# Gated cross-attention, softmax attention and a ternary-weight feed-forward over 64 sequences

A Trainium2 kernel in raw Bass, and a series of changes to it. Each change is traced through the code, then its result is given.

The kernel handles 64 batches as 16 groups of four. A first phase is software-pipelined by `turn`, which works on a new group `n`, a middle group `m`, an old group `z` and two trailing groups, `y` (its rows are quantised) and `w` (its rows are stored to `rows_q`). Each compute engine has its own `turn`, and counting semaphores alone order them: `Banks` deals the stages of `STAGES` over eight PSUM banks in rotation, `full[k]` hands a bank from the tensor engine to its reader, and `clear[k]` hands it back. For row quantisation `x3` is normalised into `fn` (`f_n`), its largest magnitude per row becomes a scale (`f_am`, `f_sc`), the scalar engine scales and rounds into `fr` (`f_r`), and the pool writes `fq` (`f_q`). After `phase1` a second phase reads those rows back through the ternary feed-forward weights.

## The inputs

The reference program's inputs, by name, type and shape:

~~~text
x: float32 [64, 128, 256]
ctx_1024: float32 [64, 128, 256]
L0_xattn_igate_w: float32 [4, 768]
L0_xattn_igate_b: float32 [4]
L0_xattn_fgate_w: float32 [4, 768]
L0_xattn_fgate_b: float32 [4]
L0_xattn_out_w: float32 [256]
L0_ffn_weight: float32 [256, 256]
L1_xattn_Wq: float32 [256, 256]
L1_xattn_Wkv: float32 [256, 512]
L1_ffn_w_gate: float32 [1024, 256]
L1_ffn_w_up: float32 [1024, 256]
L1_ffn_w_down: float32 [256, 1024]
~~~

## The kernel

This version passes the check below. Parts that the changes do not touch are left out, as marked.

~~~python
from contextlib import ExitStack
import concourse.bass as bass
from concourse import mybir
P = 128
B = 64
E = 256
NH = 4
DH = E // NH
EC = E // P
GB = 4
NG = B // GB
INNER = 1024
IC = INNER // P
AUG = DH + 1
VG = E + 2 * NH + NH
BANKS = 8
SUM_BANK = (5, 0, 1, 5)
LN_EPS = 1e-5
NORM_EPS = 1e-8
Q_EPS = 1e-5
ROUND = 12582912.0
ALU = mybir.AluOpType
ACT = mybir.ActivationFunctionType
AX = mybir.AxisListType
# ... lines 25 to 27 left out
STAGES = ("GA", "T1", "F0", "DX", "MB", "QK", "T2", "SC", "UA", "WT", "UB", "O", "TQ", "VG", "TT")
NEW, MID, OLD = {"TQ", "TT", "VG"}, {"GA", "DX", "MB", "QK", "UA", "UB"}, {"T1", "F0", "T2", "SC", "WT", "O"}
USES = {"UA": 2, "UB": 2, "TT": 2, "GA": 1, "MB": 1}
def uses(groups):
    return [(s, i) for s in STAGES if any(s in g for g in groups) for i in range(USES.get(s, GB))]
FIRST, SECOND, BODY, NEXT, LAST = (uses(g) for g in ((NEW,), (NEW, MID), (NEW, MID, OLD), (MID, OLD), (OLD,)))
ROUNDS = len(BODY) // BANKS
assert len(BODY) % BANKS == 0
def half(b):
    return ("UA" if b < GB // 2 else "UB"), b % (GB // 2)
class Banks:
    def __init__(self, order, start, before):
        count = [sum(1 for i in range(start) if i % BANKS == k) for k in range(BANKS)]
        self.at = {}
        for i, use in enumerate(order):
            k = (start + i) % BANKS
            count[k] += 1
            self.at[use] = (k, count[k] + before)
    def __call__(self, stage, i=0):
        return self.at[(stage, i)]
def build(nc, x, ctx_in, ig_w, ig_b, fg_w, fg_b, out_w, w0, wq, wkv, w_gate, w_up, w_down, out):
    rows_q = nc.dram_tensor("rows_q", [B, P, E], BF16, kind="Internal").ap()
    with ExitStack() as ctx:
        def sb(name, shape, dt=F32):
            return ctx.enter_context(nc.sbuf_tensor(name, shape, dt))
        def sem(name):
            return ctx.enter_context(nc.semaphore(name))
        ps = [ctx.enter_context(nc.psum_tensor(f"bank{k}", [P, 512], F32)) for k in range(BANKS)]
# ... lines 56 to 64 left out
        magic = sb("magic", [P, 1])
        zero = sb("zero", [P, 4])
        WX = sb("WX", [P, EC, VG])
        WGQ = sb("WGQ", [P, EC, 2 * NH])
        gate_bias = sb("gate_bias", [P, 2 * NH])
        GT = sb("GT", [P, EC, E])
        W0T = sb("W0T", [P, EC, E])
        WGU = sb("WGU", [P, EC, 2, INNER], BF16)
        WD = sb("WD", [P, IC, E], BF16)
# ... lines 74 to 107 left out
        D = sb("D", [P, GB, NH, P])
        C = sb("C", [P, GB, NH, P])
        us = sb("us", [P, GB, NH, AUG])
        usq = sb("usq", [P, GB, NH, DH])
        hvar = sb("hvar", [P, 16])
        hsum = sb("hsum", [P, 16])
        hn = sb("hn", [P, 16])
        he = sb("he", [P, 16])
        hv = sb("hv", [P, 16])
        hr = sb("hr", [P, 16])
        hh = sb("hh", [P, GB, E])
        x1 = sb("x1", [P, GB, E])
        x2 = sb("x2", [P, GB, E])
        x3 = sb("x3", [P, GB, E])
        nrm = sb("nrm", [P, GB, E])
        x1T = sb("x1T", [P, GB, E])
        x2T = sb("x2T", [P, GB, E])
        shift = sb("shift", [P, GB])
        negmax = sb("negmax", [P, GB])
        esum = sb("esum", [P, GB])
        einv = sb("einv", [P, GB])
        ew = sb("ew", [P, GB, P])
        ewT = sb("ewT", [P, GB, P])
        st = [sb(f"st{i}", [P, GB, 6]) for i in range(4)]
        mv = [sb(f"mv{i}", [P, GB, 2]) for i in range(4)]
        ve = [sb(f"ve{i}", [P, GB]) for i in range(4)]
        rs = [sb(f"rs{i}", [P, GB]) for i in range(4)]
        def flat(t):
            names = " ".join("abc"[:len(t.shape) - 1])
            return t[tuple(slice(None) for _ in t.shape)].rearrange(f"p {names} -> p ({names})")
        def rows(t, n, dt=F32):
            return flat(t).bitcast(dt).rearrange("p (r n) -> p r n", n=n) if dt != F32 else \
                flat(t).rearrange("p (r n) -> p r n", n=n)
# ... lines 141 to 149 left out
        wprep = sem("wprep")
        wpe = sem("wpe")
        sums = sem("sums")
        turned = sem("turned")
        wcopy = sem("wcopy")
        tern = sem("tern")
        ready = sem("ready")
        x_in = [sem(f"x_in{p}") for p in range(2)]
        c_in = [sem(f"c_in{p}") for p in range(2)]
        x_out = sem("x_out")
        stats = [sem(f"stats{i}") for i in range(4)]
        aggr = [sem(f"aggr{i}") for i in range(4)]
        veps = [sem(f"veps{i}") for i in range(4)]
        rstd = [sem(f"rstd{i}") for i in range(4)]
        qn_ready = sem("qn_ready")
        shift_ready = sem("shift_ready")
        mean_rstd = sem("mean_rstd")
        nrm_ready = [sem(f"nrm_ready{i}") for i in range(2)]
        d_exp = sem("d_exp")
        d_cut = sem("d_cut")
        u_copied = sem("u_copied")
        hstep = sem("hstep")
        h_var = sem("h_var")
        h_rstd = sem("h_rstd")
        h_out = sem("h_out")
        h_scaled = sem("h_scaled")
        hchain = sem("hchain")
        x1_ready = sem("x1_ready")
        x2_ready = sem("x2_ready")
        x3_ready = sem("x3_ready")
        vaug_ready = sem("vaug_ready")
        gstep = sem("gstep")
# ... lines 182 to 194 left out
        FB = 4
        fx = [xg[:, 0, :, :], xg[:, 1, :, :], cg[:, 0, :, :], cg[:, 1, :, :]]
        fn = raw[:, 0:GB, :]
        fr = raw[:, GB:2 * GB, :]
        famax = sb("famax", [P, FB])
# ... lines 200 to 214 left out
        hback = sb("hback", [P, FB])
        fo = [x3, x1]
        f_in = [sem(f"f_in{p}") for p in range(4)]
        f_out = [sem(f"f_out{p}") for p in range(2)]
        f_n = sem("f_n")
        f_am = sem("f_am")
        f_sc = sem("f_sc")
        f_r = sem("f_r")
        f_q = sem("f_q")
        q_out = sem("q_out")
# ... lines 225 to 238 left out
        def hold(name, eng, semaphore, value):
            eng.wait_ge(semaphore, value)
            eng.sem_inc(held[name], 1)
        block = ctx.enter_context(nc.Block())
        def grp(t, g):
            return t[bass.ds(g * GB, GB), :, :].rearrange("b s e -> s b e")
# ... lines 245 to 257 left out
        def feed_forward(eng, turn):
            turn(0, 0, True, False)
            with eng.Fori(0, NG // 4 - 1) as j:
                for p in range(4):
                    turn(4 * j + p + 1, (p + 1) % 4, False, False)
            for g in range(NG - 3, NG):
                turn(g, g % 4, False, g == NG - 1)
        @block.sync
        def _(sp):
# ... lines 267 to 280 left out
            def store(g):
                sp.wait_ge(x3_ready, GB * g + GB)
                sp.dma_start(grp(out, g), x3[:, :, :]).then_inc(x_out, 16)
            def load(g, p):
                sp.wait_ge(vaug_ready, GB * (g - 1))
                sp.dma_start(cg[:, p, :, :], grp(ctx_in, g)).then_inc(c_in[p], 16)
            def load_x(g, p):
                sp.wait_ge(x1_ready, g - 1)
                sp.dma_start(xg[:, p, :, :], grp(x, g)).then_inc(x_in[p], 16)
# ... lines 290 to 318 left out
            def turn(g, p, first, last):
                if not first and not (isinstance(g, int) and g + 3 >= NG):
                    q = (p + 3) % 4
                    sp.dma_start(fq[:, q, :, :], grp(rows_q, g + 3)).then_inc(f_in[q], 16)
                    sp.dma_start(fx[q], grp(out, g + 3)).then_inc(f_in[q], 16)
                sp.wait_ge(fclear[7], FB * g + FB + 1)
                sp.dma_start(grp(out, g), fo[p % 2][:, :, :]).then_inc(f_out[p % 2], 16)
# ... lines 326 to 329 left out
        def _(pe):
# ... lines 331 to 345 left out
            def total(n):
                pe.wait_ge(wprep, 2 + n)
                pe.matmul(ps[SUM_BANK[n]][:, 0:1], ones[:, :], part_abs[:, n:n + 1],
                          start=True, stop=True).then_inc(sums, 1)
# ... lines 350 to 372 left out
            def turn(bank, n, m, z, y, w, p):
                q = 1 - p
                def open_(stage, i=0):
                    k, value = bank(stage, i)
                    pe.wait_ge(clear[k], value)
                    return ps[k]
                def shut(mm, stage, i=0):
                    mm.then_inc(full[bank(stage, i)[0]], 1)
                def moved(stage, i=0):
                    k, value = bank(stage, i)
                    pe.wait_ge(clear[k], value + 1)
                for stage in STAGES:
# ... lines 385 to 409 left out
                    if stage == "TQ":
                        for b in range(GB):
                            o = open_("TQ", b)
                            pe.wait_ge(qn_ready, GB * n + b + 1)
                            if b == 0:
                                pe.wait_ge(c_in[p], 8 * (n - p) + 16)
# ... lines 416 to 505 left out
            def quant_t(i, s, g, p):
                if s == 0:
                    pe.wait_ge(f_in[p], 8 * (g - p) + 32)
                pe.wait_ge(fclear[bTq], i + 1)
                for c in range(EC):
                    mm = pe.transpose(psh[bTq][:, c * P:(c + 1) * P], fq[:, p, s, c * P:(c + 1) * P], ident_h[:, :])
                mm.then_inc(ffull[bTq], 1)
            def gate_up(i, s):
                pe.wait_ge(fclear[bTq], i + 2)
                for half in range(2):
                    for which, k in ((0, bG[half]), (1, bU[half])):
                        pe.wait_ge(fclear[k], i + 1)
                        for c in range(EC):
                            mm = pe.matmul(ps[k][:, :], fqT[:, s % 2, c, :],
                                           WGU[:, c, which, half * 512:(half + 1) * 512],
                                           start=(c == 0), stop=(c == EC - 1))
                        mm.then_inc(ffull[k], 1)
            def product_rows(i, s):
                pe.wait_ge(f_hq, i + 1)
                for half in range(2):
                    k = bH[half]
                    pe.wait_ge(fclear[k], i + 1)
                    for c in range(4):
                        cc = 4 * half + c
                        mm = pe.transpose(psh[k][:, c * P:(c + 1) * P], fhq[:, s % 2, cc * P:(cc + 1) * P], ident_h[:, :])
                    mm.then_inc(ffull[k], 1)
            def down(i, s):
                pe.wait_ge(fclear[bO], i + 1)
                for cc in range(IC):
                    if cc % 4 == 0:
                        pe.wait_ge(fclear[bH[cc // 4]], i + 2)
                    mm = pe.matmul(ps[bO][:, 0:E], fhT[:, s % 2, cc * P:(cc + 1) * P], WD[:, cc, :],
                                   start=(cc == 0), stop=(cc == IC - 1))
                mm.then_inc(ffull[bO], 1)
            quant_t(0, 0, 0, 0)
            def ffn_turn(g, p, first, last):
                for s in range(FB):
                    i = FB * g + s
                    gate_up(i, s)
                    if s < FB - 1:
                        quant_t(i + 1, s + 1, g, p)
                    elif not last:
                        quant_t(i + 1, 0, g + 1, (p + 1) % 4)
                    if s > 1 or not first:
                        product_rows(i - 2, s + 2)
                    if s > 2 or not first:
                        down(i - 3, s + 1)
            feed_forward(pe, ffn_turn)
# ... lines 554 to 559 left out
        def _(act):
            act.preload_act_table_set("natural_log_exp_and_others")
            act.wait_ge(wpe, 1)
            for c in range(EC):
                act.activation(WGQ[:, c, :], ps[0][:, 8 * c:8 * c + 8], ACT.Copy, scale=8.0)
                a = act.activation(WX[:, c, E:E + 8], ps[0][:, 16 + 8 * c:24 + 8 * c], ACT.Copy)
            a.then_inc(wcopy, 1)
            act.wait_ge(wpe, 2)
            act.activation(gate_bias[:, :], ps[1][:, 0:8], ACT.Copy)
            act.activation(head_scale[:, :], ps[1][:, 128:128 + E], ACT.Copy, bias=1.0).then_inc(wcopy, 1)
            for w in range(2):
                act.wait_ge(wpe, 3 + w)
# ... lines 572 to 574 left out
            act.activation(GT[:, :, :], ps[4][:, :].rearrange("p (c n) -> p c n", c=2), ACT.Copy,
                           scale=1.0 / 16.0).then_inc(wcopy, 1)
            pb = [ps[6][:, :].bitcast(BF16), ps[7][:, :].bitcast(BF16)]
            done = 0
# ... lines 579 to 583 left out
                    act.activation(dst, pb[c % 2][:, 0:(E if n in (0, 3) else INNER)], ACT.Copy).then_inc(wcopy, 1)
            act.wait_ge(wcopy, 19)
            act.sem_inc(ready, 1)
            def turn(bank, n, m, z, y, w, p):
                q = 1 - p
                def filled(stage, i=0):
                    k, value = bank(stage, i)
                    act.wait_ge(full[k], value)
                    return ps[k], clear[k]
                def scale_row(b):
                    if b == 0:
                        act.wait_ge(f_sc, 3 * y + 3)
                        act.wait_ge(f_q, y + 1)
                    act.activation(fr[:, b, :], fn[:, b, :], ACT.Identity, scale=fs127[:, b:b + 1],
                                   bias=magic[:, 0:1]).then_inc(f_r, 1)
                def store_rows():
                    act.wait_ge(f_q, w + 2)
                    act.dma_start(grp(rows_q, w), fq[:, 3, :, :]).then_inc(q_out, 16)
                for stage in STAGES:
                    if (stage, 0) not in bank.at:
                        continue
                    if stage == "T2" and w is not None:
                        store_rows()
                    if stage == "GA":
                        o, done = filled("GA")
                        act.activation(ncs[:, :], o[0:96, P:2 * P], ACT.Copy)
                        act.activation(am[:, 0, :], o[0:96, 0:P], ACT.Copy).then_inc(done, 1)
                    if stage in ("T1", "T2"):
                        for b in range(GB):
                            o, done = filled(stage, b)
                            act.activation((x1T if stage == "T1" else x2T)[:, b, :], o[:, 0:E], ACT.Copy).then_inc(done, 1)
                    if stage == "MB":
                        o, done = filled("MB")
                        act.activation(thr[q][:, :], o[:, 0:16], ACT.Exp).then_inc(done, 1)
                    if stage == "DX":
                        for b in range(GB):
                            o, done = filled("DX", b)
                            act.activation(D[:, b, :, :], o[:, :].rearrange("p (h s) -> p h s", h=NH),
                                           ACT.Exp).then_inc(done, 1)
                    if stage == "SC":
                        for b in range(GB):
                            o, done = filled("SC", b)
                            act.wait_ge(maxed, GB * z + b + 1)
                            act.activation(ew[:, b, :], o[:, 0:P], ACT.Exp, bias=negmax[:, b:b + 1],
                                           accum_out=esum[:, b:b + 1]).then_inc(done, 1)
                    if stage == "TQ":
                        act.wait_ge(shift_ready, n + 1)
                        for b in range(GB):
                            act.activation(qn[:, b, :], xg[:, p, b, :], ACT.Identity, scale=rs[0][:, b:b + 1],
                                           bias=shift[:, b:b + 1]).then_inc(qn_ready, 1)
                        for b in range(GB):
                            o, done = filled("TQ", b)
                            act.activation(qcT[p][:, :, b, :], o[:, :].rearrange("p (c s) -> p c s", c=4),
                                           ACT.Copy).then_inc(done, 1)
                    if stage in ("UA", "UB"):
                        for b in range(GB):
                            if half(b)[0] != stage:
                                continue
                            o, done = filled(*half(b))
                            v = o[:, 0:NH * AUG].rearrange("p (h d) -> p h d", h=NH)
                            act.activation(us[:, b, :, :], v, ACT.Copy)
                            act.activation(usq[:, b, :, :], v[:, :, 0:DH], ACT.Square).then_inc(done, 1)
                    if stage == "WT":
                        for b in range(GB):
                            o, done = filled("WT", b)
# ... lines 649 to 652 left out
                            act.activation(keyT[p][:, r, :], o[:, :], ACT.Copy).then_inc(done, 1)
                        k, value = bank("TT", EC - 1)
                        act.wait_ge(clear[k], value + 1)
                        act.sem_inc(key_ready, 1)
                    if stage == "VG":
                        for b in range(GB):
                            o, done = filled("VG", b)
                            act.activation(vg[p][:, b, :], o[:, 0:VG], ACT.Copy).then_inc(done, 1)
                            if y is not None:
                                scale_row(b)
                        act.wait_ge(gstep, 4 * n + 3)
                        act.activation(gexp[:, :, :], gabs[:, :, :], ACT.Exp, scale=-1.0).then_inc(g_exp, 1)
                        act.wait_ge(g_exp, n + 1)
                        act.activation(glog[:, :, :], gexp[:, :, :], ACT.Ln, bias=1.0).then_inc(g_log, 1)
                if w is not None and z is None:
                    store_rows()
                if y is not None and n is None:
                    for b in range(GB):
                        scale_row(b)
            schedule(act, turn)
            act.sem_inc(phase1, 1)
            act.wait_ge(phase1, 2)
            def filled2(k, i):
                act.wait_ge(ffull[k], i + 1)
            def quantised_t(i, s):
                filled2(0, i)
                act.activation(fqT[:, s % 2, :, :], ps[0][:, :].bitcast(BF16)[:, 0:E].rearrange("p (c t) -> p c t", c=EC),
                               ACT.Copy).then_inc(fclear[0], 1)
            def silu(i, s, g, p):
                if s == 0:
                    act.wait_ge(f_back, g + 1)
                for half in range(2):
                    k = 1 + 2 * half
                    filled2(k, i)
                    act.activation(fsil[:, s % 2, half, :], ps[k][:, :], ACT.Silu,
                                   scale=fback[:, p, s % FB, 0:1]).then_inc(fclear[k], 1)
            def scale_product(i, s):
                act.wait_ge(f_hs, i + 1)
                act.activation(fhr[:, s % 2, :], fh[:, s % 2, :], ACT.Identity, scale=hscale[:, s % FB:s % FB + 1],
                               bias=magic[:, 0:1]).then_inc(f_hr, 1)
            def product_t(i, s):
                for half in range(2):
                    k = 5 + half
                    filled2(k, i)
                    act.activation(fhT[:, s % 2, half * 512:(half + 1) * 512], ps[k][:, :].bitcast(BF16)[:, 0:512],
                                   ACT.Copy).then_inc(fclear[k], 1)
            quantised_t(0, 0)
            def ffn_turn(g, p, first, last):
                for s in range(FB):
                    i = FB * g + s
                    silu(i, s, g, p % 2)
                    if s or not first:
                        scale_product(i - 1, s + 3)
                    if s < FB - 1 or not last:
                        quantised_t(i + 1, s + 1)
                    if s > 1 or not first:
                        product_t(i - 2, s + 2)
            feed_forward(act, ffn_turn)
# ... lines 711 to 714 left out
        def _(pool):
# ... lines 716 to 721 left out
            pool.memset(magic[:, :], ROUND)
            pool.memset(zero[:, :], 0.0)
            pool.memset(ones[:, :], 1.0)
            pool.memset(pick[:, :, :], 0.0)
# ... lines 726 to 747 left out
            pool.affine_select(out=upto[:, :], in_=upto[:, :], compare_op=ALU.is_ge, fill=0.0,
                               base=0, pattern=[[1, P]], channel_multiplier=-1)
            pool.affine_select(out=before[:, :], in_=before[:, :], compare_op=ALU.is_gt, fill=0.0,
                               base=0, pattern=[[1, P]], channel_multiplier=-1).then_inc(consts, 1)
            for m, v in ((pick, 1.0), (unpick, -1.0)):
                for k in range(3):
                    pool.affine_select(out=m[:, :, :], in_=m[:, :, :], compare_op=ALU.not_equal, fill=v,
                                       base=-32 * k, pattern=[[-1, 16], [0, P]],
                                       channel_multiplier=1).then_inc(sel0, 1)
                    n += 1
                    pool.wait_ge(sel0, n)
            pool.sem_inc(ready, 1)
            def power(i, group):
                pool.wait_ge(veps[i], group + 1)
                pool.tensor_tensor(rs[i][:, :], ve[i][:, :], minus_half[:, 0:GB], ALU.pow).then_inc(rstd[i], 1)
            def cut(bank, m):
                for b in range(GB):
                    k, value = bank("DX", b)
                    hold("pool", pool, clear[k], value + 1)
                    pool.affine_select(out=D[:, b, :, :], in_=D[:, b, :, :], compare_op=ALU.is_ge, fill=0.0,
                                       base=0, pattern=[[0, NH], [1, P]], channel_multiplier=-1).then_inc(d_cut, 1)
            def turn(bank, n, m, z, y, w, p):
                if m is not None:
                    cut(bank, m)
                if z is not None:
                    power(2, z)
                def scale_heads(b):
                    k, value = bank(*half(b))
                    pool.wait_ge(clear[k], value + 1)
                    pool.tensor_tensor(hh[:, b, :].rearrange("p (h d) -> p h d", h=NH), us[:, b, :, 0:DH],
                                       head_scale[:, :].rearrange("p (h d) -> p h d", h=NH),
                                       ALU.mult).then_inc(h_scaled, 1)
                if m is not None:
                    scale_heads(0)
                    scale_heads(1)
                if n is not None:
                    power(0, n)
                    pool.wait_ge(rstd[0], n + 1)
                    pool.tensor_tensor(shift[:, :], mv[0][:, :, 0], rs[0][:, :], ALU.mult).then_inc(mean_rstd, 1)
                    pool.wait_ge(mean_rstd, n + 1)
                    pool.tensor_tensor(shift[:, :], zero[:, 0:GB], shift[:, :], ALU.subtract).then_inc(shift_ready, 1)
                if m is not None:
                    scale_heads(2)
                    scale_heads(3)
                    pool.wait_ge(h_var, m + 1)
                    pool.tensor_tensor(hr[:, :], hv[:, :], minus_half[:, :], ALU.pow).then_inc(h_rstd, 1)
                if z is not None:
                    power(3, z)
                if m is not None:
                    power(1, m)
                if n is not None:
                    for b in range(GB):
                        k, value = bank("VG", b)
                        pool.wait_ge(clear[k], value + 1)
                        mean = vg[p][:, b, E + 2 * NH:VG].unsqueeze(2).broadcast_to([P, NH, DH])
                        pool.tensor_tensor(vaug[p][:, b, :, 0:DH], cg[:, p, b, :].rearrange("p (h d) -> p h d", h=NH),
                                           mean, ALU.subtract).then_inc(vaug_ready, 1)
                if y is not None:
                    pool.wait_ge(f_r, GB * y + GB)
                    pool.wait_ge(q_out, 16 * y + 16)
                    pool.tensor_tensor(fq[:, 3, :, :], fr[:, :, :],
                                       magic[:, 0:1].unsqueeze(1).broadcast_to([P, GB, E]),
                                       ALU.subtract).then_inc(f_q, 1)
            schedule(pool, turn)
            def ffn_round(i, s):
                pool.wait_ge(f_hr, i + 1)
                pool.tensor_tensor(fhq[:, s % 2, :], fhr[:, s % 2, :], magic[:, 0:1].broadcast_to([P, INNER]),
                                   ALU.subtract).then_inc(f_hq, 1)
            def ffn_turn(g, p, first, last):
                for s in range(FB):
                    if s or not first:
                        ffn_round(FB * g + s - 1, s + 3)
            feed_forward(pool, ffn_turn)
            ffn_round(B - 1, 3)
        @block.vector
        def _(dve):
# ... lines 824 to 826 left out
            def link(ins):
                chain[0] += 1
                ins.then_inc(hstep, 1)
                dve.wait_ge(hstep, chain[0])
            def part_sum(n):
                dve.wait_ge(wload[2 + n], 16)
                dve.tensor_reduce(part_abs[:, n:n + 1], w_raw[n], AX.XY, ALU.add,
                                  apply_absolute_value=True).then_inc(wprep, 1)
            part_sum(0)
            for n, count in enumerate((E * E, INNER * E, INNER * E, INNER * E)):
# ... lines 837 to 839 left out
                link(dve.tensor_scalar(mean_abs[:, n:n + 1], ps[SUM_BANK[n]][:, 0:1], 1.0 / count, Q_EPS,
                                       ALU.mult, ALU.max))
                link(dve.reciprocal(mean_inv[:, n:n + 1], mean_abs[:, n:n + 1]))
                link(dve.tensor_scalar(w_raw[n], w_raw[n], mean_inv[:, n:n + 1], ROUND, ALU.mult, ALU.add))
                link(dve.tensor_scalar(w_raw[n], w_raw[n], ROUND, 1.0, ALU.subtract, ALU.min))
                if n == 3:
                    dve.wait_ge(turned, 2)
                dve.tensor_scalar(w_tern[n], w_raw[n], -1.0, None, ALU.max).then_inc(tern, 1)
            link(dve.tensor_scalar(down_scale[:, :], mean_abs[:, 3:4], 1.0 / 127.0, None, ALU.mult))
            for k in range(BANKS):
                dve.sem_inc(clear[k], 1)
# ... lines 851 to 855 left out
            dve.sem_inc(ready, 1)
            def statistics(i, src, group):
                for b in range(GB):
                    dve.bn_stats(st[i][:, b, :], src[:, b, :]).then_inc(stats[i], 1)
                hold("dve", dve, stats[i], GB * group + GB)
                for b in range(GB):
                    dve.bn_aggr(mv[i][:, b, :], st[i][:, b, :]).then_inc(aggr[i], 1)
                dve.wait_ge(aggr[i], GB * group + GB)
                dve.tensor_scalar(ve[i][:, :], mv[i][:, :, 1], LN_EPS, 64.0 if i == 0 else 1.0,
                                  ALU.add, ALU.mult).then_inc(veps[i], 1)
            def normalise(i, dst, src, group, done):
                dve.wait_ge(rstd[i], group + 1)
                for b in range(GB):
                    dve.tensor_scalar(dst[:, b, :], src[:, b, :], mv[i][:, b, 0:1], rs[i][:, b:b + 1],
                                      ALU.subtract, ALU.mult).then_inc(done, 1)
            def turn(bank, n, m, z, y, w, p):
                q = 1 - p
                def filled(stage, i=0):
                    k, value = bank(stage, i)
                    dve.wait_ge(full[k], value)
                    return ps[k], clear[k]
                def moved(stage, i):
                    k, value = bank(stage, i)
                    dve.wait_ge(clear[k], value + 1)
                def cut_product(pair):
                    dve.wait_ge(d_cut, GB * m + 2 * pair + 2)
                    for odd in range(2):
                        o, done = filled("QK", 2 * pair + odd)
                        view = [t[:, 2 * pair:2 * pair + 2, odd::2, :] for t in (C, D)]
                        dve.tensor_tensor(view[0], o[:, :].rearrange("p (b h s) -> p b h s", b=2, h=2),
                                          view[1], ALU.mult).then_inc(done, 1)
                if m is not None:
                    moved("GA", 0)
                    dve.tensor_tensor_scan(out=am[:, 1, :], data0=am[:, 0, :], data1=am[:, 0, :], initial=-3.0e38,
                                           op0=ALU.max, op1=ALU.max).then_inc(am_ready, 1)
                    dve.wait_ge(am_ready, m + 1)
                    dve.tensor_copy(hi_b[:, :, :], am[:, :, :]).then_inc(sstep, 1)
                    dve.wait_ge(sstep, 3 * m + 1)
                    dve.scalar_tensor_tensor(out=r1[:, :, :], in0=hi_b[:, :, :], scalar=below[0:96, 0:1],
                                             in1=am[:, :, :], op0=ALU.mult, op1=ALU.add).then_inc(sstep, 1)
                    dve.wait_ge(sstep, 3 * m + 2)
                    dve.tensor_copy(mid_b[:, :, :], r1[:, :, :]).then_inc(sstep, 1)
                    dve.wait_ge(sstep, 3 * m + 3)
                    dve.scalar_tensor_tensor(out=spl[q][:, :, :], in0=mid_b[:, :, :], scalar=below[0:96, 1:2],
                                             in1=r1[:, :, :], op0=ALU.mult, op1=ALU.add).then_inc(spl_ready, 1)
                    dve.tensor_tensor(mT[:, :], ncs[0:16, :], am[0:16, 1, :], ALU.subtract).then_inc(m_ready, 1)
                if y is not None:
                    if not isinstance(y, int) or y > 0:
                        dve.wait_ge(f_r, GB * y)
                    normalise(3, fn, x3, y, f_n)
                if z is not None:
                    for b in range(GB):
                        o, done = filled("F0", b)
                        dve.scalar_tensor_tensor(out=x2[:, b, :], in0=o[:, 0:E], scalar=mean_abs[:, 0:1],
                                                 in1=x1[:, b, :], op0=ALU.mult, op1=ALU.add).then_inc(done, 1)
                    moved("F0", GB - 1)
                    statistics(2, x2, z)
                if y is not None:
                    dve.wait_ge(f_n, GB * y + GB)
                    dve.tensor_reduce(famax[:, :], fn[:, :, :], AX.X, ALU.max,
                                      apply_absolute_value=True).then_inc(f_am, 1)
                if z is not None:
                    normalise(2, nrm, x2, z, nrm_ready[1])
                if y is not None:
                    dve.wait_ge(f_am, y + 1)
                    dve.tensor_scalar(fscale[:, :], famax[:, :], Q_EPS, None, ALU.max).then_inc(f_sc, 1)
                if m is not None:
                    cut_product(0)
                if y is not None:
                    dve.wait_ge(f_sc, 3 * y + 1)
                    dve.reciprocal(fainv[:, :], fscale[:, :]).then_inc(f_sc, 1)
                    for k in range(2):
                        dve.tensor_scalar(back[:, bass.ds(y * GB, GB), k], fscale[:, :], mean_abs[:, 1 + k:2 + k],
                                          1.0 / 127.0, ALU.mult, ALU.mult).then_inc(fsc1, 1)
                    dve.wait_ge(f_sc, 3 * y + 2)
                    dve.tensor_scalar(fs127[:, :], fainv[:, :], 127.0, None, ALU.mult).then_inc(f_sc, 1)
                if m is not None:
                    cut_product(1)
                if z is not None:
                    for b in range(GB):
                        k, value = bank("SC", b)
# ... lines 937 to 940 left out
                    dve.reciprocal(einv[:, :], esum[:, :]).then_inc(inved, 1)
                if n is not None:
                    dve.wait_ge(x_in[p], 8 * (n - p) + 16)
                    statistics(0, xg[:, p, :, :], n)
                if m is not None:
                    for b in range(GB):
                        moved(*half(b))
                        dve.tensor_reduce(hvar[:, 4 * b:4 * b + 4], usq[:, b, :, :], AX.X, ALU.add).then_inc(u_copied, 1)
                    sums = us[:, :, :, DH:AUG].rearrange("p b h o -> p (b h o)")
                    dve.scalar_tensor_tensor(out=hn[:, :], in0=sums, scalar=-1.0, in1=sums,
                                             op0=ALU.mult, op1=ALU.max).then_inc(hchain, 1)
                    dve.wait_ge(hchain, 5 * m + 1)
                    dve.tensor_tensor(he[:, :], hn[:, :], thr[q][:, :], ALU.max).then_inc(hchain, 1)
# ... lines 954 to 956 left out
                    dve.scalar_tensor_tensor(out=he[:, :], in0=hn[:, :], scalar=LN_EPS * DH, in1=hn[:, :],
                                             op0=ALU.mult, op1=ALU.mult).then_inc(hchain, 1)
                    dve.wait_ge(hchain, 5 * m + 4)
                    dve.wait_ge(u_copied, GB * m + GB)
                    dve.tensor_tensor(hsum[:, :], hvar[:, :], he[:, :], ALU.add).then_inc(hchain, 1)
                    dve.wait_ge(hchain, 5 * m + 5)
                    dve.tensor_scalar(hv[:, :], hsum[:, :], 1.0 / DH, None, ALU.mult).then_inc(h_var, 1)
                if z is not None:
                    dve.wait_ge(inved, z + 1)
                    if not isinstance(z, int) or z > 0:
                        dve.wait_ge(x_out, 16 * z)
                    for b in range(GB):
                        o, done = filled("O", b)
                        dve.scalar_tensor_tensor(out=x3[:, b, :], in0=o[:, 0:E], scalar=einv[:, b:b + 1],
                                                 in1=x2[:, b, :], op0=ALU.mult, op1=ALU.add).then_inc(done, 1)
                    moved("O", GB - 1)
                    dve.sem_inc(x3_ready, GB)
                    statistics(3, x3, z)
                if m is not None:
                    dve.wait_ge(h_rstd, m + 1)
                    dve.wait_ge(h_scaled, GB * m + GB)
                    heads = hh[:, :, :].rearrange("p b (h d) -> p (b h) d", h=NH)
                    dve.tensor_tensor(heads, heads, hr[:, :].unsqueeze(2).broadcast_to([P, GB * NH, DH]),
                                      ALU.mult).then_inc(h_out, 1)
                    dve.wait_ge(h_out, m + 1)
                    dve.tensor_tensor(x1[:, :, :], xg[:, q, :, :], hh[:, :, :], ALU.add).then_inc(x1_ready, 1)
                    dve.wait_ge(x1_ready, m + 1)
                    statistics(1, x1, m)
                rep = [P, 3, GB, NH]
                if n is not None:
                    moved("VG", GB - 1)
                    dve.tensor_tensor(gates[:, :, :], vg[p][:, :, E:E + 2 * NH],
                                      gate_bias[:, :].unsqueeze(1).broadcast_to([P, GB, 2 * NH]),
                                      ALU.add).then_inc(gstep, 1)
                    dve.wait_ge(gstep, 4 * n + 1)
                    dve.tensor_scalar(gneg[:, :, :], gates[:, :, NH:], -1.0, None, ALU.mult).then_inc(gstep, 1)
                    dve.wait_ge(gstep, 4 * n + 2)
                    dve.tensor_tensor(gabs[:, :, :], gates[:, :, NH:], gneg[:, :, :], ALU.max).then_inc(gstep, 1)
# ... lines 995 to 1008 left out
            def scales(g, p):
                dve.tensor_copy(fback[:, p, :, :], back[:, bass.ds(g * FB, FB), :]).then_inc(f_back, 1)
# ... lines 1011 to 1024 left out
            def row_scale(i, s):
                dve.wait_ge(f_hm, i + 1)
                dve.tensor_scalar(hback[:, s % FB:s % FB + 1], hmax[:, s % FB:s % FB + 1], Q_EPS, None,
                                  ALU.max).then_inc(fsc2, 1)
            def row_inverse(i, s):
                dve.wait_ge(fsc2, 3 * i + 1)
                dve.reciprocal(hinv[:, s % FB:s % FB + 1], hback[:, s % FB:s % FB + 1]).then_inc(fsc2, 1)
                dve.tensor_scalar(hmax[:, s % FB:s % FB + 1], hback[:, s % FB:s % FB + 1], down_scale[:, 0:1], None,
                                  ALU.mult).then_inc(fsc2, 1)
                dve.wait_ge(fsc2, 3 * i + 2)
                dve.tensor_scalar(hscale[:, s % FB:s % FB + 1], hinv[:, s % FB:s % FB + 1], 127.0, None,
                                  ALU.mult).then_inc(f_hs, 1)
            def ffn_out(i, s, g, p):
                if s == 0:
                    dve.wait_ge(f_out[p % 2], 8 * (g - p % 2) + 16)
                    dve.wait_ge(f_in[p], 8 * (g - p) + 32)
                dve.wait_ge(ffull[7], i + 1)
                dve.wait_ge(fsc2, 3 * i + 3)
                dve.scalar_tensor_tensor(out=fo[p % 2][:, s, :], in0=ps[7][:, 0:E],
                                         scalar=hmax[:, s % FB:s % FB + 1], in1=fx[p][:, s % FB, :],
                                         op0=ALU.mult, op1=ALU.add).then_inc(fclear[7], 1)
            scales(0, 0)
            def ffn_turn(g, p, first, last):
                for s in range(FB):
                    i = FB * g + s
                    ffn_mul(i, s, g, p % 2)
                    if s > 2:
                        ffn_out(i - 3, s - 3, g, p)
                    elif not first:
                        ffn_out(i - 3, s + 1, g - 1, (p - 1) % 4)
                    row_scale(i, s)
                    row_inverse(i, s)
                    if s == 1 and not last:
                        scales(g + 1, 1 - p % 2)
# ... lines 1059 to 1063 left out
_INS = ['x', 'ctx_1024', 'L0_xattn_igate_w', 'L0_xattn_igate_b', 'L0_xattn_fgate_w', 'L0_xattn_fgate_b',
        'L0_xattn_out_w', 'L0_ffn_weight', 'L1_xattn_Wq', 'L1_xattn_Wkv', 'L1_ffn_w_gate', 'L1_ffn_w_up',
        'L1_ffn_w_down']
_OUTS = [((64, 128, 256), 'float32')]
def kernel(**inputs):
# ... lines 1069 to 1074 left out
    for name in _INS:
        a = _np.ascontiguousarray(inputs[name])
        arrays[f"in_{name}_dram"] = a
        args.append(nc.dram_tensor(f"in_{name}_dram", a.shape, _mybir.dt.from_np(a.dtype), kind="ExternalInput").ap())
    for i, (shape, dtype) in enumerate(_OUTS):
        dt = _mybir.dt.from_np(_np.dtype(dtype))
        args.append(nc.dram_tensor(f"out_{i}_dram", shape, dt, kind="ExternalOutput").ap())
# ... lines 1082 to 1085 left out
~~~

## The check

Each version is built for the chip and then run in the instruction-level simulator with its race detector on. The run must end, and the outputs must be finite and agree with the reference within bounds. A version can fail by a data race (a PSUM bank conflict among them), a semaphore race, a deadlock, NaN or inf, wrong values, a read of memory that it has not written, or a refusal by the build. The simulator fills memory that was never written with NaN and refuses most reads of bytes that still belong to an earlier tile.

## Change 1, to the kernel above

~~~diff
--- before.py
+++ after.py
@@ -122,7 +122,7 @@
         nrm = sb("nrm", [P, GB, E])
         x1T = sb("x1T", [P, GB, E])
         x2T = sb("x2T", [P, GB, E])
-        shift = sb("shift", [P, GB])
+        shift = [sb(f"shift{i}", [P, GB]) for i in range(2)]
         negmax = sb("negmax", [P, GB])
         esum = sb("esum", [P, GB])
         einv = sb("einv", [P, GB])
@@ -162,8 +162,8 @@
         veps = [sem(f"veps{i}") for i in range(4)]
         rstd = [sem(f"rstd{i}") for i in range(4)]
         qn_ready = sem("qn_ready")
-        shift_ready = sem("shift_ready")
-        mean_rstd = sem("mean_rstd")
+        shift_ready = [sem(f"shift_ready{i}") for i in range(2)]
+        mean_rstd = [sem(f"mean_rstd{i}") for i in range(2)]
         nrm_ready = [sem(f"nrm_ready{i}") for i in range(2)]
         d_exp = sem("d_exp")
         d_cut = sem("d_cut")
@@ -596,12 +596,21 @@
                         act.wait_ge(f_q, y + 1)
                     act.activation(fr[:, b, :], fn[:, b, :], ACT.Identity, scale=fs127[:, b:b + 1],
                                    bias=magic[:, 0:1]).then_inc(f_r, 1)
+                def normalise_rows():
+                    act.wait_ge(shift_ready[1], y + 1)
+                    if not isinstance(y, int) or y > 0:
+                        act.wait_ge(f_r, GB * y)
+                    for b in range(GB):
+                        act.activation(fn[:, b, :], x3[:, b, :], ACT.Identity, scale=rs[3][:, b:b + 1],
+                                       bias=shift[1][:, b:b + 1]).then_inc(f_n, 1)
                 def store_rows():
                     act.wait_ge(f_q, w + 2)
                     act.dma_start(grp(rows_q, w), fq[:, 3, :, :]).then_inc(q_out, 16)
                 for stage in STAGES:
                     if (stage, 0) not in bank.at:
                         continue
+                    if stage == "F0" and y is not None:
+                        normalise_rows()
                     if stage == "T2" and w is not None:
                         store_rows()
                     if stage == "GA":
@@ -627,10 +636,10 @@
                             act.activation(ew[:, b, :], o[:, 0:P], ACT.Exp, bias=negmax[:, b:b + 1],
                                            accum_out=esum[:, b:b + 1]).then_inc(done, 1)
                     if stage == "TQ":
-                        act.wait_ge(shift_ready, n + 1)
+                        act.wait_ge(shift_ready[0], n + 1)
                         for b in range(GB):
                             act.activation(qn[:, b, :], xg[:, p, b, :], ACT.Identity, scale=rs[0][:, b:b + 1],
-                                           bias=shift[:, b:b + 1]).then_inc(qn_ready, 1)
+                                           bias=shift[0][:, b:b + 1]).then_inc(qn_ready, 1)
                         for b in range(GB):
                             o, done = filled("TQ", b)
                             act.activation(qcT[p][:, :, b, :], o[:, :].rearrange("p (c s) -> p c s", c=4),
@@ -665,6 +674,7 @@
                         act.wait_ge(g_exp, n + 1)
                         act.activation(glog[:, :, :], gexp[:, :, :], ACT.Ln, bias=1.0).then_inc(g_log, 1)
                 if w is not None and z is None:
+                    normalise_rows()
                     store_rows()
                 if y is not None and n is None:
                     for b in range(GB):
@@ -760,6 +770,12 @@
             def power(i, group):
                 pool.wait_ge(veps[i], group + 1)
                 pool.tensor_tensor(rs[i][:, :], ve[i][:, :], minus_half[:, 0:GB], ALU.pow).then_inc(rstd[i], 1)
+            def shifts(k, i, group):
+                pool.wait_ge(rstd[i], group + 1)
+                pool.tensor_tensor(shift[k][:, :], mv[i][:, :, 0], rs[i][:, :], ALU.mult).then_inc(mean_rstd[k], 1)
+                pool.wait_ge(mean_rstd[k], group + 1)
+                pool.tensor_tensor(shift[k][:, :], zero[:, 0:GB], shift[k][:, :],
+                                   ALU.subtract).then_inc(shift_ready[k], 1)
             def cut(bank, m):
                 for b in range(GB):
                     k, value = bank("DX", b)
@@ -782,10 +798,7 @@
                     scale_heads(1)
                 if n is not None:
                     power(0, n)
-                    pool.wait_ge(rstd[0], n + 1)
-                    pool.tensor_tensor(shift[:, :], mv[0][:, :, 0], rs[0][:, :], ALU.mult).then_inc(mean_rstd, 1)
-                    pool.wait_ge(mean_rstd, n + 1)
-                    pool.tensor_tensor(shift[:, :], zero[:, 0:GB], shift[:, :], ALU.subtract).then_inc(shift_ready, 1)
+                    shifts(0, 0, n)
                 if m is not None:
                     scale_heads(2)
                     scale_heads(3)
@@ -793,6 +806,7 @@
                     pool.tensor_tensor(hr[:, :], hv[:, :], minus_half[:, :], ALU.pow).then_inc(h_rstd, 1)
                 if z is not None:
                     power(3, z)
+                    shifts(1, 3, z)
                 if m is not None:
                     power(1, m)
                 if n is not None:
@@ -899,10 +913,6 @@
                     dve.scalar_tensor_tensor(out=spl[q][:, :, :], in0=mid_b[:, :, :], scalar=below[0:96, 1:2],
                                              in1=r1[:, :, :], op0=ALU.mult, op1=ALU.add).then_inc(spl_ready, 1)
                     dve.tensor_tensor(mT[:, :], ncs[0:16, :], am[0:16, 1, :], ALU.subtract).then_inc(m_ready, 1)
-                if y is not None:
-                    if not isinstance(y, int) or y > 0:
-                        dve.wait_ge(f_r, GB * y)
-                    normalise(3, fn, x3, y, f_n)
                 if z is not None:
                     for b in range(GB):
                         o, done = filled("F0", b)
~~~

This moves the normalisation of `x3` into `fn` from the vector engine to the scalar engine, as `normalise_rows` fed by a pool-side `shifts`, and splits `shift`, `shift_ready` and `mean_rstd` in two. Two things are to be checked: whether `normalise_rows` runs exactly once for each group that waits on `f_n`, and whether `x3`, `rs[3]`, `mv[3]` and `shift[1]` stay unchanged until their readers on other engines finish.

`uses` gives `F0` banks only to turns that carry a `z`. `shift_ready[1]` reaches y + 1 through `statistics(3, x3, z)` late in the turn of z = y, and `x3` has one buffer, so y = z - 1. Groups 0 to 14 meet `F0` once each, in the turns z = 1 to 15. Group 15 comes in a turn without `z`, where w is 14 and `if w is not None and z is None:` makes the call. Sixteen calls of four activations bring `f_n` to 64, which is `GB * y + GB` for y = 15.

The vector engine waits for that `f_n` value before stage `O` rewrites `x3`. The increments sit on the activations, and the Trainium skill's PSUM page says engine-attached updates fire on completion, so every read for y is over. `statistics(3, x3, z)` comes later and raises `veps[3]`; `power(3, z)` and `shifts(1, 3, z)` follow it, so `rs[3]` and `shift[1]` change after those reads. The pool read `mv[3]` before `shift_ready[1]` rose, hence before `f_n`. `fn` is rewritten only after `f_r` shows the previous group's rows scaled.

Verdict: it passes the check.

Result: the version passed the check.

## Change 2, on top of change 1

~~~diff
--- before.py
+++ after.py
@@ -674,7 +674,6 @@
                         act.wait_ge(g_exp, n + 1)
                         act.activation(glog[:, :, :], gexp[:, :, :], ACT.Ln, bias=1.0).then_inc(g_log, 1)
                 if w is not None and z is None:
-                    normalise_rows()
                     store_rows()
                 if y is not None and n is None:
                     for b in range(GB):
~~~

This removes the call of `normalise_rows` from the scalar engine's branch for turns where `w` is set and `z` is None, leaving the call at stage `F0`. Two things are to be checked: whether `f_n` reaches `GB * y + GB` in every turn where the vector engine waits for it, and whether `store_rows` in that branch still finds its wait on `f_q` satisfiable.

`F0` belongs to `OLD`, so only turns with a `z` list it; elsewhere `if (stage, 0) not in bank.at:` skips the remaining call. `normalise_rows` needs `shift_ready[1]` at y + 1, which the pool raises only after `statistics(3, x3, z)` late in the turn of z = y. So y trails z by one, and group 15 is due in a turn where `z` is None. Groups 0 to 14 leave `f_n` at 15 × 4 = 60. The vector engine's `if y is not None:` does not ask about `z`, and waits there for 4 × 15 + 4 = 64. No instruction is left that adds to `f_n`.

`store_rows` in the branch serves w = 14. Its `f_q` value w + 2 stands for the pool's work on group 14, issued one turn earlier, so this wait is met.

The scalar engine then enters `scale_row(0)` and waits for `f_sc` at 48. It stays at 45, because group 15's three increments follow the blocked `tensor_reduce`. `f_r` stays at 60 while the pool needs 64, and `act.sem_inc(phase1, 1)` is never reached.

Verdict: it deadlocks.

Result: the version deadlocked.

~~~text
DeadlockException: Deadlock detected!
simulate(): machine quiescent with 11 timeline(s) still parked — deadlock:
  The program has branches, so an instruction said to be still to come may never run.
  Core 0: DVE is stuck at I-6068 (TensorReduce, kernel.py:924): f_n (Sem194) is 60 and must be >= 64. Everything found on this core that adds to it has run; ACT I-3848 (Activation, kernel.py:604) is the last in program order.
  Core 0: SP is stuck at I-156 (DMACopy, kernel.py:316): f_q (Sem198) is 16 and must be >= 17. PL I-4773 (TensorTensor, kernel.py:821) would add 1, but comes 1 instruction after I-4772, where PL is stuck.
[cut]
~~~

## Change 3, on top of change 1

~~~diff
--- before.py
+++ after.py
@@ -806,7 +806,6 @@
                     pool.tensor_tensor(hr[:, :], hv[:, :], minus_half[:, :], ALU.pow).then_inc(h_rstd, 1)
                 if z is not None:
                     power(3, z)
-                    shifts(1, 3, z)
                 if m is not None:
                     power(1, m)
                 if n is not None:
@@ -913,6 +912,10 @@
                     dve.scalar_tensor_tensor(out=spl[q][:, :, :], in0=mid_b[:, :, :], scalar=below[0:96, 1:2],
                                              in1=r1[:, :, :], op0=ALU.mult, op1=ALU.add).then_inc(spl_ready, 1)
                     dve.tensor_tensor(mT[:, :], ncs[0:16, :], am[0:16, 1, :], ALU.subtract).then_inc(m_ready, 1)
+                if y is not None:
+                    if not isinstance(y, int) or y > 0:
+                        dve.wait_ge(f_r, GB * y)
+                    normalise(3, fn, x3, y, f_n)
                 if z is not None:
                     for b in range(GB):
                         o, done = filled("F0", b)
~~~

This drops the pool's call `shifts(1, 3, z)` and adds `normalise(3, fn, x3, y, f_n)` to the vector engine's `turn`, leaving the scalar engine's `normalise_rows` and its calls in place. Two things are to be checked: whether each row of `fn` has one writer per group, with `f_n` counting it once, and whether `shift_ready[1]` reaches every value that `normalise_rows` awaits.

`normalise(3, fn, x3, y, f_n)` writes the four rows of `fn` on the vector engine with four increments of `f_n`, and `normalise_rows` is still called to write the same rows with four more. Each row therefore has two writers with no line between them, and `f_n` would rise by 8 per group. This fault is not met first: the scalar engine waits before its first write, and for y = 0 the vector engine's own four increments satisfy `GB * y + GB` = 4.

The only line that raises `shift_ready[k]` is in `shifts`, and the one call left is `shifts(0, 0, n)`. `shift_ready[1]` stays at 0. In the turn z = 1, y = 0, the scalar engine finishes `GA` and `T1`, then blocks at `F0` on `act.wait_ge(shift_ready[1], y + 1)`, which asks for 1.

`DX` comes after `F0`, so its banks are never cleared. The pool blocks in `cut` and never issues `power(2, 1)`; the vector engine blocks in `normalise(2, nrm, x2, z, nrm_ready[1])`, needing `rstd[2]` at 2. `QK` use 3 lies eight uses after `DX` use 0, in the same bank, so the tensor engine stops too.

Verdict: it deadlocks.

Result: the version deadlocked.

~~~text
DeadlockException: Deadlock detected!
simulate(): machine quiescent with 54 timeline(s) still parked — deadlock:
  core 0 I-3352: parked on SemWait { wait: SyncWait { sync_type: semaphore, id: 156, ant_name: Some("shift_ready1"), wait_mode: sem_ge_imm, wait_value: Some(1), wait_reg: None }, receive_overhead_ns: 8 }
  core 0 I-3353: parked on DeviceAcquire { device: Engine { engine: Activation, component: WAIT_STAGE }, role: OTHER, parts: DeviceParts { mask: 65535, mode: 0 } }
  core 0 I-3354: parked on DeviceAcquire { device: Engine { engine: Activation, component: WAIT_STAGE }, role: OTHER, parts: DeviceParts { mask: 65535, mode: 0 } }
  core 0 I-3355: parked on DeviceAcquire { device: Engine { engine: Activation, component: WAIT_STAGE }, role: OTHER, parts: DeviceParts { mask: 65535, mode: 0 } }
[cut]
~~~
